# A change to a kernel

A Trainium2 kernel in raw Bass. Each change is traced through the code before it is run; then its result is given, and at the end why.

## The inputs

The reference program's inputs, by name, type and shape:

~~~text
L0_attn_x: float32 [16, 512, 128]
L0_attn_sf_w: float32 [128, 128]
L0_attn_sf_b: float32 [128]
L0_attn_mask: float32 [128, 128]
L0_attn_wq: float32 [128, 128]
L0_attn_bq: float32 [128]
L0_attn_wk: float32 [128, 128]
L0_attn_bk: float32 [128]
L0_attn_wv: float32 [128, 128]
L0_attn_bv: float32 [128]
L0_attn_wo: float32 [128, 128]
L0_attn_bo: float32 [128]
L0_attn_ff1_w: float32 [512, 128]
L0_attn_ff1_b: float32 [512]
L0_attn_ff2_w: float32 [128, 512]
L0_attn_ff2_b: float32 [128]
L0_attn_g1: float32 [128]
L0_attn_b1: float32 [128]
L0_attn_g2: float32 [128]
L0_attn_b2: float32 [128]
L0_attn_g3: float32 [128]
L0_attn_b3: float32 [128]
L0_ffn_wg: float32 [32, 128]
L0_ffn_w1: float32 [32, 128, 128]
L0_ffn_w2: float32 [32, 128, 128]
L0_ffn_w3: float32 [32, 128, 128]
L0_ffn_sw1: float32 [128, 128]
L0_ffn_sw2: float32 [128, 128]
L0_ffn_sw3: float32 [128, 128]
~~~

## The kernel

This version passes the check below. Parts that the changes do not touch are left out, as marked.

~~~python
from contextlib import ExitStack
import concourse.bass as bass
from concourse import mybir
FP32 = mybir.dt.float32
BF16 = mybir.dt.bfloat16
I32 = mybir.dt.int32
U32 = mybir.dt.uint32
ALU = mybir.AluOpType
ACT = mybir.ActivationFunctionType
AX = mybir.AxisListType.X
P = 128
NB, SEQ, D = 16, 512, 128
TILES = SEQ // P
# ... lines 14 to 17 left out
NTOK = NB * SEQ
# ... lines 19 to 22 left out
SLOTS = 20
# ... lines 24 to 32 left out
class Batch:
    def __init__(self, r, k, copies=2):
        self.r, self.k, self.copies = r, k, copies
        self.n = copies * r + k
        self.par = k % copies
        self.half = r + k // copies
    def shift(self, by):
        return Batch(self.r, self.k + by, self.copies)
    def live(self):
        return not isinstance(self.n, int) or 0 <= self.n < NB
def after(engine, semaphore, value):
    if isinstance(value, int) and value <= 0:
        return
    engine.wait_ge(semaphore, value)
def due(b, slot, at):
    sequence = b.shift(-(at // SLOTS))
    return sequence if at % SLOTS == slot and sequence.live() else None
# ... lines 50 to 62 stand in the diff
    x_v = x.rearrange("b (t p) d -> b p t d", p=P)
    out_v = out.rearrange("b (t p) d -> b p t d", p=P)
    slots = nc.dram_tensor("slots", [NE * CAP, ROW], FP32, kind="Internal").ap()
    slots_v = slots.rearrange("(e c p) r -> e p c r", p=P, c=CT)
    ysum = [nc.dram_tensor(f"ysum{i}", [NTOK + CAP, D], FP32, kind="Internal").ap() for i in range(2)]
    ysum_v = [y[0:NTOK, :].rearrange("(b t p) d -> b p t d", p=P, t=TILES) for y in ysum]
    z = nc.dram_tensor("z", [NTOK, D], FP32, kind="Internal").ap()
    z_v = z.rearrange("(b t p) d -> b p t d", p=P, t=TILES)
    xT = nc.dram_tensor("xT", [NB, D, SEQ], FP32, kind="Internal").ap()
    with ExitStack() as ctx:
        place = ctx
        def sb(name, shape, dt=FP32):
            return place.enter_context(nc.sbuf_tensor(name, shape, dt))
        def pair(name, shape, dt=FP32):
            return [sb(f"{name}_{i}", shape, dt) for i in range(2)]
        def sem(name):
            return ctx.enter_context(nc.semaphore(name))
        SFT, MASKT, SFW = sb("SFT", [P, D]), sb("MASKT", [P, D]), sb("SFW", [P, D])
        WQ, WK, WV, WO = sb("WQ", [P, D]), sb("WK", [P, D]), sb("WV", [P, D]), sb("WO", [P, D])
        FF1, FF2 = sb("FF1", [P, FFC * P]), sb("FF2", [P, FFC, D])
        WG = sb("WG", [P, NE])
        SW1, SW2, SW3 = sb("SW1", [P, D]), sb("SW2", [P, D]), sb("SW3", [P, D])
        SFB, BV, BO, FF2B = sb("SFB", [P, D]), sb("BV", [P, D]), sb("BO", [P, D]), sb("FF2B", [P, D])
        BQ, BK, BQS = sb("BQ", [P, 1]), sb("BK", [P, 1]), sb("BQS", [P, 1])
        G1, B1, G2, B2 = sb("G1", [P, 1]), sb("B1", [P, 1]), sb("G2", [P, 1]), sb("B2", [P, 1])
        G3, B3, FF1B = sb("G3", [P, 1]), sb("B3", [P, 1]), sb("FF1B", [P, FFC])
        IDENT = sb("IDENT", [P, P])
        CAUSAL = sb("CAUSAL", [P, 2 * P])
        EARLIER, ALLONE = sb("EARLIER", [P, P], BF16), sb("ALLONE", [P, P], BF16)
        NEGHALF, EPS, ZERO, STEP = (sb(n, [P, TILES]) for n in ("NEGHALF", "EPS", "ZERO", "STEP"))
        IOTA_I = sb("IOTA_I", [P, NE], I32)
# ... lines 94 to 100 stand in the diff
        X, X1B, XFB = pair("X", [P, TILES, D]), pair("X1B", [P, TILES, D]), pair("XFB", [P, TILES, D])
        X1 = sb("X1", [P, TILES, D])
        XM = sb("XM", [P, TILES, D])
        XS = sb("XS", [P, TILES, D])
        NORM_C, NORM_D = sb("NORM_C", [P, TILES, D]), sb("NORM_D", [P, TILES, D])
        NORM = [NORM_C, NORM_C, NORM_D]
        NORMT_C, NORMT_D = sb("NORMT_C", [P, SEQ]), sb("NORMT_D", [P, SEQ])
        NORMT = [NORMT_C, NORMT_C, NORMT_D]
        STATS = [sb(f"STATS{i}", [P, TILES, 6]) for i in range(4)]
        MV = [sb(f"MV{i}", [P, TILES, 2]) for i in range(4)]
        VE = [sb(f"VE{i}", [P, TILES]) for i in range(4)]
        RSTD = [sb(f"RSTD{i}", [P, TILES]) for i in range(4)]
        QF, KF = sb("QF", [P, SEQ]), sb("KF", [P, SEQ])
        QP = [sb(f"QP{i}", [P, SEQ], BF16) for i in range(3)]
# ... lines 115 to 152 left out
        dve_slots = sem("dve_slots")
        (xsf_ready, n1_ready, t1_done, n1T_ready, sf_done, x1_ready, x_used, n2_ready, t2_done,
         n2T_ready, q_done, q01_ready, qr_ready, q2_ready, q3_ready, k_done, k01_ready, kr_ready, k2_ready,
         k3_ready, v_done, v_ready) = (sem(n) for n in (
            "xsf_ready", "n1_ready", "t1_done", "n1T_ready", "sf_done", "x1_ready", "x_used",
# ... lines 158 to 164 left out
        (ct_done, ctT_ready, wo_done, xm_ready, xs_ready, n3_ready, t3_done, n3T_ready, ff2_done,
         xf_ready) = (sem(n) for n in ("ct_done", "ctT_ready", "wo_done", "xm_ready", "xs_ready", "n3_ready",
                                       "t3_done", "n3T_ready", "ff2_done", "xf_ready"))
        ff1_done, h1_ready = sem("ff1_done"), sem("h1_ready")
        (x2_ready, t4_done, x2T_ready, logits_done, lg_ready, rmax_ready, exs_ready, ex_ready, rz_ready,
         sw_ready, sel_ready, wm_ready, counts_done, pos_ready, carry_ready, rws_ready, row_ready,
         idx_ready) = (sem(n) for n in (
            "x2_ready", "t4_done", "x2T_ready", "logits_done", "lg_ready", "rmax_ready", "exs_ready", "ex_ready",
            "rz_ready", "sw_ready", "sel_ready", "wm_ready", "counts_done", "pos_ready", "carry_ready",
# ... lines 174 to 189 left out
        def _(sp):
            sp.dma_start(X[0][:, :, :], x_v[0]).then_inc(x_in[0], 16)
            for dst, src in consts[0::2]:
                sp.dma_start(dst, src).then_inc(const_in, 16)
            def iteration(b):
                c, e, nxt = b.shift(1), b.shift(-2), b.shift(2)
                if nxt.live() and not (isinstance(nxt.n, int) and nxt.n == 0):
                    after(sp, x_used, nxt.n - 1)
                    sp.dma_start(X[nxt.par][:, :, :], x_v[bass.ds(nxt.n, 1)].rearrange("o p t d -> (o p) t d")
                                 ).then_inc(x_in[nxt.par], 16)
                if e.live():
                    sp.wait_ge(x2_ready, e.n + 1)
                    sp.dma_start(ysum_v[0][bass.ds(e.n, 1)].rearrange("o p t d -> (o p) t d"),
                                 ROWS[e.par][:, :, 0:D]).then_inc(y_stored[e.par], 16)
                    sp.wait_ge(x2T_ready, e.n + 1)
                    sp.dma_start(xT[bass.ds(e.n, 1)].rearrange("o d t -> (o d) t"), X2T[:, :]).then_inc(xT_saved, 16)
                if c.live():
                    after(sp, sc_ready, SLOTS * (c.n - 1))
                    if isinstance(c.n, int) and c.n == 1:
                        sp.wait_ge(second_zeroed, 2)
                    for stack, parts, order, ready in (
                            (QS, QP, PARTS_Q, (q01_ready, q2_ready, q3_ready)),
                            (KS, KP, PARTS_K, (k01_ready, k2_ready, k3_ready))):
                        for part in range(3):
                            sp.wait_ge(ready[part], c.n + 1)
                            for at in range(NS):
                                if order[at] == part:
                                    sp.dma_start(
                                        stack[c.par][DH * at:DH * (at + 1), :, :],
# ... lines 219 to 225 stand in the diff
            nc.gpsimd.memset(CAUSAL[:, :], 1.0).then_inc(setup_pool, 1)
            nc.gpsimd.memset(EARLIER[:, :], 1.0).then_inc(setup_pool, 1)
            nc.gpsimd.memset(NEGHALF[:, :], -0.5).then_inc(setup_pool, 1)
            nc.gpsimd.memset(EPS[:, :], LN_EPS).then_inc(setup_pool, 1)
            nc.gpsimd.memset(ZERO[:, :], 0.0).then_inc(setup_pool, 1)
            nc.gpsimd.memset(STEP[:, :], float(SEQ)).then_inc(setup_pool, 1)
            nc.gpsimd.iota(IOTA_I[:, :], pattern=[[1, NE]], base=0, channel_multiplier=0).then_inc(setup_pool, 1)
            nc.gpsimd.iota(TOK_I[:, :], pattern=[[P, CT]], base=0, channel_multiplier=1).then_inc(setup_pool, 1)
            pool.wait_ge(setup_pool, 9)
            nc.gpsimd.affine_select(out=IDENT[:, :], in_=IDENT[:, :], compare_op=ALU.not_equal, fill=1.0, base=0,
                                    pattern=[[-1, P]], channel_multiplier=1).then_inc(setup_pool, 1)
            causal2 = CAUSAL[:, :].rearrange("p (a q) -> p a q", a=2)
            nc.gpsimd.affine_select(out=causal2, in_=causal2, compare_op=ALU.is_ge, fill=0.0, base=0,
                                    pattern=[[0, 2], [1, P]], channel_multiplier=-1).then_inc(setup_pool, 1)
            nc.gpsimd.affine_select(out=EARLIER[:, :], in_=EARLIER[:, :], compare_op=ALU.is_gt, fill=0.0, base=0,
# ... lines 241 to 270 left out
            def iteration(b):
                for s in range(SLOTS):
# ... lines 273 to 283 left out
                    if c := due(b, s, POOL_AT["x1b"]):
                        pool.wait_ge(x1_ready, c.n + 1)
# ... lines 286 to 309 left out
                    if d := due(b, s, POOL_AT["xs"]):
                        pool.wait_ge(xm_ready, d.n + 1)
# ... lines 312 to 316 left out
                    if e := due(b, s, POOL_AT["exs"]):
                        pool.wait_ge(rmax_ready, e.n + 1)
# ... lines 319 to 326 left out
                    if e := due(b, s, POOL_AT["wm"]):
                        pool.wait_ge(sel_ready, e.n + 1)
                        pool.wait_ge(sw_ready, e.n + 1)
                        nc.gpsimd.tensor_tensor(WM[:, :, :], SW[:, :, :], SEL[:, 0:TILES, :], ALU.mult
                                                ).then_inc(wm_ready, 1)
                    if f := due(b, s, POOL_AT["row"]):
                        pool.wait_ge(rws_ready, f.n + 1)
                        nc.gpsimd.tensor_tensor(ROWS[f.par][:, :, W_AT:W_AT + NE], WM[:, :, :],
                                                RWS[:, :].unsqueeze(2).to_broadcast([P, TILES, NE]),
                                                ALU.mult).then_inc(row_ready, 1)
                        after(pool, tok_next, f.n)
                        nc.gpsimd.tensor_tensor(ROWS[f.par][:, :, ID_AT], TOK[:, 0:TILES], ZERO[:, :], ALU.add
                                                ).then_inc(row_ready, 1)
# ... lines 340 to 351 stand in the diff
            nc.vector.memset(CARRY[:, :], 0.0).then_inc(setup_dve, 1)
            nc.vector.memset(O[:, :], 0.0).then_inc(setup_dve, 1)
            nc.vector.memset(QS[0][:, :, :], 0.0).then_inc(setup_dve, 1)
            dve.wait_ge(setup_pool, SETUP_POOL)
            for i in range(2):
                nc.vector.memset(VONE[i][:, :, :, DH:DH + 1], 1.0).then_inc(setup_dve, 1)
            dve.wait_ge(setup_dve, 1)
# ... lines 359 to 372 stand in the diff
            def normalise(i, dst, src, b):
                dve.wait_ge(rstd_ready[i], b.n + 1)
                for t in range(TILES):
                    last = nc.vector.tensor_scalar(dst[:, t, 0:D], src[:, t, :], MV[i][:, t, 0:1],
                                                   RSTD[i][:, t:t + 1], ALU.subtract, ALU.mult)
                return last
            def tiles(psum):
                return psum[:, :].rearrange("p (t d) -> p t d", t=TILES)
            def mask_group(b, s):
                hg, j = divmod(s, 5)
                dve.wait_ge(sc_ready, SLOTS * b.n + s + 1)
                if j == 0:
                    after(dve, pv_done, 4 * b.n + hg - 1)
                src = SC[:, 2 * (s % 2):2 * (s % 2) + 2, :]
                dst = ATT[hg % 2][:, j, :, :]
# ... lines 388 to 398 left out
            def context(b, hg, step):
                lc = LC[:, :].rearrange("p (t h r) -> p t h r", t=TILES, h=4)
                if step == 0:
                    dve.wait_ge(ot_done, 4 * b.n + hg + 1)
                    return nc.vector.tensor_scalar(DEN[:, :, :], lc[:, :, :, DH], SUM_EPS, None, ALU.add)
                if step == 1:
                    return nc.vector.reciprocal(RDEN[:, :, :], DEN[:, :, :])
                dst = CTX[:, :, 4 * DH * hg:4 * DH * (hg + 1)].rearrange("p t (h c) -> p t h c", h=4)
                if hg == 0:
                    after(dve, ct_done, b.n)
                nc.vector.tensor_tensor(dst, lc[:, :, :, 0:DH],
                                        RDEN[:, :, :].unsqueeze(3).to_broadcast([P, TILES, 4, DH]),
                                        ALU.mult).then_inc(ctx_ready, 1)
                return None
            def iteration(b):
# ... lines 414 to 440 stand in the diff
                        nc.vector.tensor_tensor(
# ... lines 442 to 496 stand in the diff
                        dve.wait_ge(ex_ready, e.n + 1)
                        last = nc.vector.tensor_reduce(ZSUM[:, :], EX[:, :, :], AX, ALU.add)
                    if e := due(b, s, DVE_AT["group_eq"]):
                        last = nc.vector.tensor_tensor(
                            NEG[:, :, :].rearrange("p (t g) m -> p t g m", t=TILES),
                            GI[:, :, 0:TOPG].unsqueeze(2).to_broadcast([P, TILES, GROUPS, TOPG]),
                            IOTA_E[:, 0:GROUPS].unsqueeze(1).unsqueeze(3).to_broadcast([P, TILES, GROUPS, TOPG]),
                            ALU.not_equal)
# ... lines 505 to 511 stand in the diff
                        last = nc.vector.scalar_tensor_tensor(
                            out=ML[:, :, :].rearrange("p t (g m) -> p (t g) m", g=GROUPS),
                            in0=LEFT[:, :].unsqueeze(2).to_broadcast([P, TILES * GROUPS, GE]), scalar=-1e30,
# ... lines 515 to 525 stand in the diff
                        for t in range(TILES):
                            last = nc.vector.tensor_tensor(
                                EQE[:, t, :, :],
                                IX[:, t, 0:TOPK].unsqueeze(1).to_broadcast([P, NE, TOPK]),
                                IOTA_E[:, :].unsqueeze(2).to_broadcast([P, NE, TOPK]), ALU.is_equal)
                    if e := due(b, s, DVE_AT["sel"]):
                        after(dve, row_ready, 2 * e.n)
# ... lines 533 to 550 stand in the diff
                        last = nc.vector.tensor_tensor(PB[:, :, :], POS[:, :, :],
                                                       SLOT0[:, :].unsqueeze(1).to_broadcast([P, TILES, NE]),
                                                       ALU.add)
                    if f := due(b, s, DVE_AT["rws"]):
                        after(dve, row_ready, 2 * f.n)
# ... lines 556 to 578 stand in the diff
                return y[first:last, :].rearrange("(c p) d -> p c d", p=P)
            fills = [(slots_v[i], FILL[:, :, :]) for i in range(NE)]
            fills += [(rows_of(ysum[1], i * CAP, (i + 1) * CAP), FILL[:, :, 0:D]) for i in range(WHOLE)]
            fills += [(rows_of(ysum[1], WHOLE * CAP, NTOK), FILL[:, 0:(NTOK - WHOLE * CAP) // P, 0:D])]
            fills += [(rows_of(y, NTOK, NTOK + CAP), FILL[:, :, 0:D]) for y in ysum]
            assert len(fills) == FILLS
            for dst, src in consts[1::2]:
                act.dma_start(dst, src).then_inc(const_in, 16)
            act.wait_ge(setup_dve, SETUP_DVE - 1)
            act.wait_ge(const_in, CONST_IN)
            nc.scalar.mul(BQS[:, :], BQ[:, :], DH ** -0.5).then_inc(setup_act, 1)
            def relu_group(b, s):
                hg, j = divmod(s, 5)
                act.wait_ge(relu_dve, SLOTS * b.n + s + 1)
                if j == 0:
                    after(act, pv_done, 4 * b.n + hg - 1)
                src = SC[:, 2 * (s % 2):2 * (s % 2) + 2, :]
                dst = ATT[hg % 2][:, j, :, :]
# ... lines 597 to 603 left out
            def save_context(b, hg):
                act.wait_ge(pv_done, 4 * b.n + hg + 1)
                after(act, ot_done, 4 * b.n + hg)
                nc.scalar.copy(OSB[:, :], O[:, :]).then_inc(o_saved, 1)
            def iteration(b):
                for s in range(SLOTS):
# ... lines 610 to 614 left out
                    for hg in range(4):
                        if q := due(b, s, ACT_AT["save"] + 5 * hg):
                            save_context(q, hg)
# ... lines 618 to 657 left out
                                             scale=G3[:, :]).then_inc(n3T_ready, 1)
                    for i in range(FFC):
                        if d := due(b, s, ACT_AT["h1"][i]):
                            act.wait_ge(ff1_done, FFC * d.n + i + 1)
                            if i == 0:
                                after(act, ff2_done, d.n)
                            nc.scalar.activation(H1[:, i, :], (LB, LC)[i % 2][:, :], ACT.Relu, bias=FF1B[:, i:i + 1]
                                                 ).then_inc(h1_ready, 1)
                    if e := due(b, s, ACT_AT["x2T"]):
                        act.wait_ge(t4_done, e.n + 1)
                        after(act, logits_done, e.n)
                        after(act, xT_saved, 16 * e.n)
                        nc.scalar.copy(X2T[:, :], LC[:, :]).then_inc(x2T_ready, 1)
                    if e := due(b, s, ACT_AT["exp"]):
# ... lines 672 to 678 stand in the diff
            pe.wait_ge(setup_pool, SETUP_POOL)
            pe.wait_ge(const_in, CONST_IN)
            LA_USERS = {"t1": (n1T_ready, 1, 1), "logits": (lg_ready, 1, 1), "sf": (x1_ready, 1, 1),
                        "t2": (n2T_ready, 1, 1), "q": (q01_ready, 1, 1), "k": (k01_ready, 1, 1),
                        "v": (v_ready, 1, 1), "counts": (pos_ready, 1, 1)}
            LB_USERS = {"ct": (ctT_ready, 1, 1), "wo": (xm_ready, 1, 1),
                        "t3": (n3T_ready, 1, 1), "ff2": (xf_ready, 1, 1)}
            LC_USERS = {"t4": (x2T_ready, 1, 1)}
            LC_USERS.update({f"by_token_{hg}": (ctx_ready, 4, hg + 1) for hg in range(4)})
            for i in range(FFC):
                (LB_USERS, LC_USERS)[i % 2][f"ff1_{i}"] = (h1_ready, FFC, i + 1)
            def start_of(user):
                if user.startswith("by_token"):
                    return PE_AT["by_token"] + 5 * int(user[-1])
                at = PE_AT[user.split("_")[0]]
                return at[int(user[-1]) if user.startswith("ff1") else 0] if isinstance(at, tuple) else at
            def bank_read(users, user, sequence):
                start = start_of(user)
                others = sorted((name for name in users if name != user),
                                key=lambda name: (start - start_of(name)) % SLOTS)
# ... lines 699 to 712 left out
            def scores(b, s):
                hg, j = divmod(s, 5)
                if s == 0:
                    pe.wait_ge(stack_in[b.par], STACKED * (b.half + 1))
                after(pe, relu_act, SLOTS * b.n + s - 1)
# ... lines 718 to 722 left out
                for i in range(2):
                    head = 4 * hg + 2 * (j % 2) + i
# ... lines 725 to 729 left out
                    else:
                        block(4 * hg + 2 * i, bank + i, 0, 2)
                        last = block(4 * hg + 2 * i + 1, bank + i, 2 * P, 2)
                last.then_inc(sc_ready, 1)
            def context(b, hg, key):
                pe.wait_ge(relu_act, SLOTS * b.n + 5 * hg + (2, 4, 5, 4)[key])
                if key == 0:
                    pe.wait_ge(v_ready, b.n + 1)
                    after(pe, o_saved, 4 * b.n + hg)
                a = ATT[hg % 2]
                for i in range(4):
                    if key == 0:
                        att = a[:, i // 2, i % 2, :]
                    elif key == 1:
                        att = a[:, 2 + i // 2, i % 2, P:512]
                    elif key == 2:
                        att = a[:, 4, i // 2, 2 * P * (i % 2):2 * P * (i % 2 + 1)]
                    else:
                        att = a[:, 2 + i // 2, i % 2, 0:P]
                    last = nc.tensor.matmul(O[32 * i:32 * i + DH + 1, key * P:SEQ], VONE[b.par][:, key, 4 * hg + i, :],
                                            att, start=key == 0, stop=key == 2)
                if key == 2:
                    last.then_inc(pv_done, 1)
            def context_by_token(b, hg):
                pe.wait_ge(o_saved, 4 * b.n + hg + 1)
                bank_read(LC_USERS, f"by_token_{hg}", b)
                transposes(LC, lambda t: OSB[:, t * P:(t + 1) * P]).then_inc(ot_done, 1)
            def iteration(b):
                for s in range(SLOTS):
                    if b.live():
                        scores(b, s)
                    for key in (0, 1, 3, 2):
                        for hg in range(4):
                            if q := due(b, s, PE_AT["pv"][key] + 5 * hg):
                                context(q, hg, key)
                    for hg in range(4):
                        if q := due(b, s, PE_AT["by_token"] + 5 * hg):
                            context_by_token(q, hg)
# ... lines 768 to 822 left out
                        bank_read(LC_USERS, "t4", e)
                        transposes(LC, lambda t: ROWS[e.par][:, t, 0:D]).then_inc(t4_done, 1)
                    if e := due(b, s, PE_AT["logits"]):
                        pe.wait_ge(x2T_ready, e.n + 1)
                        bank_read(LA_USERS, "logits", e)
                        by_token(LA, X2T, WG[:, :], NE).then_inc(logits_done, 1)
                    if e := due(b, s, PE_AT["counts"]):
                        pe.wait_ge(sel_ready, e.n + 1)
                        bank_read(LA_USERS, "counts", e)
                        nc.tensor.matmul(LA[:, 0:(TILES + 1) * NE], EARLIER[:, :],
                                         SEL[:, :, :].rearrange("p t e -> p (t e)"), start=True, stop=False)
                        for t in range(1, TILES + 1):
                            for before in range(t):
                                last = nc.tensor.matmul(LA[:, t * NE:(t + 1) * NE], ALLONE[:, :],
# ... lines 837 to 843 stand in the diff
        W1, W2, W3 = pair("W1", [P, D]), pair("W2", [P, D]), pair("W3", [P, D])
        LIST = pair("LIST", [P, CT, ROW])
        WCOL = pair("WCOL", [P, CT])
        IDS = pair("IDS", [P, CT], I32)
        XE, SH, HT = pair("XE", [P, SEQ]), pair("SH", [P, SEQ]), pair("HT", [P, SEQ])
        XSH = sb("XSH", [P, SEQ])
        OUTB, ZB = pair("OUTB", [P, CT, D]), sb("ZB", [P, TILES, D])
        list_in = [sem("list_in0"), sem("list_in1")]
        held = sem("held")
        added = [sem("added0"), sem("added1")]
        xsh_in, z_stored, tr_done, xe_ready, h1_done, h_done, silu_done, ht_ready, ffn_done, out_saved, ids_ready = (
            sem(n) for n in ("xsh_in", "z_stored", "tr_done", "xe_ready", "eh1_done", "h_done", "silu_done",
                             "ht_ready", "ffn_done", "out_saved", "ids_ready"))
        PAIRS = NE // 2
# ... lines 858 to 865 left out
        def run_pairs(engine, pair_of):
            pair_of(0, True, False)
            with engine.Fori(1, PAIRS - 1) as p:
# ... lines 869 to 871 left out
        def _(sp):
            for i in range(2):
                sp.wait_ge(rows_sent[i], SENT * NB // 2)
                sp.wait_ge(y_stored[i], 16 * NB // 2)
            sp.wait_ge(xT_saved, 16 * NB)
            def store_z(p):
                sp.wait_ge(out_saved, (p + 1) * NCH)
                sp.dma_start(z_v[bass.ds(p, 1)].rearrange("o p t d -> (o p) t d"), ZB[:, :, :]).then_inc(z_stored, 16)
            def pair_of(p, first, last):
                for q in range(2):
                    e = p * 2 + q
                    after(sp, out_saved, (p - 1) * NCH + 4 * q + 3)
                    sp.dma_start(LIST[q][:, :, :], slots_v[bass.ds(e, 1)].rearrange("o p c r -> (o p) c r")
                                 ).then_inc(list_in[q], 16)
                    sp.dma_start(WCOL[q][:, :].unsqueeze(2),
                                 slots_v[bass.ds(e, 1), :, :, bass.ds(e + W_AT, 1)].rearrange(
                                     "o p c r -> (o p) c r"), allow_slow_non_contiguous=True).then_inc(list_in[q], 16)
                    for dst, src in ((W1, w1), (W3, w3), (W2, w2)):
                        sp.dma_start(dst[q][:, :], src[bass.ds(e, 1)].rearrange("o i j -> (o i) j")
# ... lines 891 to 893 left out
                sp.dma_start(XSH[:, :], xT[bass.ds(p, 1)].rearrange("o d t -> (o d) t")).then_inc(xsh_in, 16)
                if last:
                    store_z(p)
            run_pairs(sp, pair_of)
        @block.gpsimd
        def _(pool):
            def pair_of(p, first, last):
                for q in range(2):
# ... lines 902 to 904 left out
                    for k, (who, tile0, n) in enumerate(CHUNKS):
                        if who != q:
                            continue
                        if k % 4 < 2:
                            pool.wait_ge(out_saved, p * NCH + k + 1 + k % 4)
                            after(pool, held, p * 4 + q * 2 + k % 4)
                            nc.gpsimd.tensor_tensor(POOL_HOLD[:, :], ZERO[:, :], ZERO[:, :], ALU.add).then_inc(held, 1)
# ... lines 912 to 1021 left out
        place = final_scope
# ... lines 1023 to 1032 left out
        def run_last(engine, step, lag):
            for b in range(DEPTH):
                step(Batch(0, b, DEPTH))
            with engine.Fori(1, NB // DEPTH) as r:
                for k in range(DEPTH):
                    step(Batch(r, k, DEPTH))
            for b in range(NB, NB + lag):
                step(Batch(0, b, DEPTH))
        @block.sync
        def _(sp):
            for q in range(2):
                sp.wait_ge(added[q], ADDED * PAIRS)
            sp.wait_ge(z_stored, 16 * PAIRS)
            def load(b):
                after(sp, res_ready, b.n - DEPTH + 1)
                for dst, src in ((Y0, ysum_v[0]), (Y1, ysum_v[1]), (Z, z_v)):
                    sp.dma_start(dst[b.par][:, :, :], src[bass.ds(b.n, 1)].rearrange("o p t d -> (o p) t d")
                                 ).then_inc(y_in[b.par], 16)
            run_last(sp, load, 0)
        @block.gpsimd
        def _(pool):
            def step(b):
# ... lines 1055 to 1066 left out
            run_last(pool, step, 2)
        @block.vector
        def _(dve):
            def step(b):
# ... lines 1071 to 1096 left out
            run_last(dve, step, 3)
        @block.scalar
        def _(act):
# ... lines 1100 to 1104 left out
            for stored in out_stored:
                act.wait_ge(stored, 16 * NB // DEPTH)
# ... lines 1107 to 1109 left out
def kernel(**inputs):
# ... lines 1111 to 1134 left out
    args.append(nc.dram_tensor("out_0_dram", (NB, SEQ, D), _mybir.dt.float32, kind="ExternalOutput").ap())
# ... lines 1136 to 1138 left out
~~~

## The check

Each version is built for the chip and then run in the instruction-level simulator with its race detector on. The run must end, and the outputs must be finite and agree with the reference within bounds. A version can fail by a data race, a semaphore race, a deadlock, NaN or inf, wrong values, a read of memory that it has not written, or a refusal by the build. The simulator fills memory that was never written with NaN and refuses most reads of bytes that still belong to an earlier tile. The race detector takes semaphore waits and drains, with what follows from them, as order. Queue order serves between TensorE's matmuls and transposes, except in the row-tile case below; on another engine it does not order a compute instruction's write after an earlier compute instruction's read, whatever the distance. It also counts as data races, when nothing orders them, two engines on one PSUM bank and 32-partition quadrant, reads included; two matmuls from different row tiles of one tiling mode into one bank and quadrant; and two Pool instructions in which different Q7 cores both read or both write the same 16 partitions, the cores being counted from each operand's start partition. A wait on an engine's compute instruction covers its earlier compute instructions. Most reads of SBUF or PSUM bytes last written under another tensor's name are refused, padding included.

## Change 1, to the kernel above

~~~diff
--- before.py
+++ after.py
@@ -50,13 +50,8 @@
 def done_before(sequence, at, other):
     count = sequence.n - (other - at) // SLOTS
     return min(count, NB) if isinstance(count, int) else count
-def run_sequences(engine, iteration):
-    for b in range(-2, 6):
-        iteration(Batch(0, b))
-    with engine.Fori(3, NB // 2 - 1) as r:
-        iteration(Batch(r, 0))
-        iteration(Batch(r, 1))
-    for b in range(NB - 2, NB + 4):
+def run_sequences(iteration):
+    for b in range(-2, NB + 4):
         iteration(Batch(0, b))
 def build(nc, x, sfT, maskT, wqT, wkT, wvT, woT, ff1T, ff2T, sf_b, bq, bk, bv, bo, ff1_b, ff2_b,
           g1, b1, g2, b2, g3, b3, wgT, w1, w2, w3, sw1, sw2, sw3, out):
@@ -94,7 +89,7 @@
         IOTA_E, SLOT0 = sb("IOTA_E", [P, NE]), sb("SLOT0", [P, NE])
         TOK_I, TOK = sb("TOK_I", [P, CT], I32), sb("TOK", [P, CT])
         FILL = sb("FILL", [P, CT, ROW])
-        TICK, HOLD, POOL_HOLD = sb("TICK", [P, 1]), sb("HOLD", [P, 9]), sb("POOL_HOLD", [P, TILES])
+        TICK, POOL_HOLD = sb("TICK", [P, 1]), sb("POOL_HOLD", [P, TILES])
         HOLDS = pair("HOLDS", [P, 1])
         seq_scope = ExitStack()
         place = seq_scope
@@ -219,7 +214,7 @@
                                         parts[part][:, :].rearrange_multi_partition(
                                             "(d h) t -> d h t", d=DH).to_physical()
                                     ).then_inc(stack_in[c.par], 16)
-            run_sequences(sp, iteration)
+            run_sequences(iteration)
         @seq_block.gpsimd
         def _(pool):
             nc.gpsimd.memset(IDENT[:, :], 0.0).then_inc(setup_pool, 1)
@@ -340,12 +335,10 @@
                     for at in range(TILES * TOPK):
                         if f := due(b, s, POOL_AT["scatter"][at]):
                             scatter(f, at)
-            run_sequences(pool, iteration)
+            run_sequences(iteration)
         @seq_block.vector
         def _(dve):
             ticks = [0]
-            def base(b):
-                return (b.n + 2) * SLOTS
             nc.vector.memset(FILL[:, :, :], 0.0).then_inc(setup_dve, 1)
             nc.vector.memset(ALLONE[:, :], 1.0).then_inc(setup_dve, 1)
             nc.vector.memset(SEL[:, :, :], 0.0).then_inc(setup_dve, 1)
@@ -359,14 +352,11 @@
             nc.vector.tensor_scalar(FILL[:, :, ID_AT], TOK[:, :], float(NTOK), None, ALU.add).then_inc(setup_dve, 1)
             dve.wait_ge(const_in, CONST_IN)
             nc.vector.tensor_tensor(SFW[:, :], SFT[:, :], MASKT[:, :], ALU.mult).then_inc(setup_dve, 1)
-            def hold(place):
-                nc.vector.memset(HOLD[:, place:place + 1], 0.0)
             def stats(i, src):
                 for t in range(TILES):
                     last = nc.vector.bn_stats(STATS[i][:, t, :], src[:, t, :])
                 return last
             def aggregate(i):
-                hold(i)
                 for t in range(TILES):
                     last = nc.vector.bn_aggr(MV[i][:, t, :], STATS[i][:, t, :])
                 last.then_inc(aggr_done[i], 1)
@@ -414,27 +404,28 @@
                 for s in range(SLOTS):
                     if b.live():
                         mask_group(b, s)
-                    after(dve, dve_slots, base(b) + s)
-                    last = None
+                    after(dve, dve_slots, ticks[0])
+                    last, owed = None, False
                     if c := due(b, s, DVE_AT["stats0"]):
                         dve.wait_ge(x_in[c.par], 16 * (c.half + 1))
                         last = stats(0, X[c.par])
                     if c := due(b, s, DVE_AT["norm0"]):
                         after(dve, t2_done, c.n)
                         normalise(0, NORM[0], X[c.par], c).then_inc(n1_ready, 1)
-                        last = None
+                        owed, last = owed or last is not None, None
                     if c := due(b, s, DVE_AT["x1"]):
                         dve.wait_ge(sf_done, c.n + 1)
                         dve.wait_ge(xsf_ready, c.n + 1)
                         nc.vector.tensor_tensor(X1[:, :, :], tiles(LA), X1[:, :, :], ALU.add
                                                        ).then_inc(x1_ready, 1)
-                        last = None
+                        owed, last = owed or last is not None, None
                     if c := due(b, s, DVE_AT["stats1"]):
+                        dve.wait_ge(x1_ready, c.n + 1)
                         last = stats(1, X1)
                     if c := due(b, s, DVE_AT["norm1"]):
                         dve.wait_ge(t1_done, c.n + 1)
                         normalise(1, NORM[1], X1, c).then_inc(n2_ready, 1)
-                        last = None
+                        owed, last = owed or last is not None, None
                     if c := due(b, s, DVE_AT["v_out"]):
                         dve.wait_ge(v_done, c.n + 1)
                         after(dve, pv_done, 4 * (c.n - 1))
@@ -442,55 +433,57 @@
                             VONE[c.par][:, :, :, 0:DH], LA[:, :].rearrange("p (t h c) -> p t h c", t=TILES, h=NH),
                             BV[:, :].rearrange("p (h c) -> p h c", h=NH).unsqueeze(1).to_broadcast(
                                 [P, TILES, NH, DH]), ALU.add).then_inc(v_ready, 1)
-                        last = None
+                        owed, last = owed or last is not None, None
                     for step, name in enumerate(("den", "rden", "ctx")):
                         for hg in range(4):
                             if q := due(b, s, DVE_AT[name] + 5 * hg):
-                                last = context(q, hg, step)
+                                owed, last = owed or last is not None, context(q, hg, step)
                     if d := due(b, s, DVE_AT["xm"]):
                         dve.wait_ge(wo_done, d.n + 1)
                         dve.wait_ge(x_used, d.n + 1)
                         after(dve, xs_ready, d.n)
                         nc.vector.tensor_tensor(XM[:, :, :], tiles(LB), X1B[d.par][:, :, :], ALU.add
                                                        ).then_inc(xm_ready, 1)
-                        last = None
+                        owed, last = owed or last is not None, None
                     if d := due(b, s, DVE_AT["stats2"]):
+                        dve.wait_ge(xm_ready, d.n + 1)
                         last = stats(2, XM)
                     if d := due(b, s, DVE_AT["norm2"]):
                         after(dve, t3_done, d.n)
                         normalise(2, NORM[2], XM, d).then_inc(n3_ready, 1)
-                        last = None
+                        owed, last = owed or last is not None, None
                     if d := due(b, s, DVE_AT["xf"]):
                         dve.wait_ge(ff2_done, d.n + 1)
                         dve.wait_ge(xs_ready, d.n + 1)
                         nc.vector.tensor_tensor(XS[:, :, :], tiles(LB), XS[:, :, :], ALU.add
                                                        ).then_inc(xf_ready, 1)
-                        last = None
+                        owed, last = owed or last is not None, None
                     if e := due(b, s, DVE_AT["stats3"]):
+                        dve.wait_ge(xf_ready, e.n + 1)
                         last = stats(3, XS)
                     if e := due(b, s, DVE_AT["norm3"]):
                         after(dve, rows_sent[e.par], SENT * e.half)
                         after(dve, y_stored[e.par], 16 * e.half)
                         normalise(3, ROWS[e.par], XS, e).then_inc(x2_ready, 1)
-                        last = None
+                        owed, last = owed or last is not None, None
                     if e := due(b, s, DVE_AT["lg"]):
                         dve.wait_ge(logits_done, e.n + 1)
                         nc.vector.tensor_copy(LG[:, :, :], LA[:, 0:TILES * NE].rearrange(
                             "p (t e) -> p t e", t=TILES)).then_inc(lg_ready, 1)
-                        last = None
+                        owed, last = owed or last is not None, None
                     if e := due(b, s, DVE_AT["group_max"]):
+                        dve.wait_ge(lg_ready, e.n + 1)
                         nc.vector.tensor_reduce(GM[:, :, :], LG[:, :, :].rearrange(
                             "p t (g m) -> p (t g) m", g=GROUPS), AX, ALU.max)
                         after(dve, exs_ready, e.n)
                         nc.vector.tensor_reduce(RMAX[:, :], LG[:, :, :], AX, ALU.max
                                                        ).then_inc(rmax_ready, 1)
-                        last = None
+                        owed, last = owed or last is not None, None
                     if e := due(b, s, DVE_AT["group_top"]):
-                        hold(4)
+                        dve.wait_ge(rmax_ready, e.n + 1)
                         for t in range(TILES):
                             last = nc.vector.max(GM8[:, t, :], GM[:, t, :])
                     if e := due(b, s, DVE_AT["group_idx"]):
-                        hold(5)
                         for t in range(TILES):
                             last = nc.vector.max_index(GI[:, t, :], GM8[:, t, :], GM[:, t, :])
                     if e := due(b, s, DVE_AT["ex_sum"]):
@@ -505,7 +498,7 @@
                     if e := due(b, s, DVE_AT["rz"]):
                         after(dve, sw_ready, e.n)
                         nc.vector.reciprocal(RZ[:, :], ZSUM[:, :]).then_inc(rz_ready, 1)
-                        last = None
+                        owed, last = owed or last is not None, None
                     if e := due(b, s, DVE_AT["group_left"]):
                         last = nc.vector.tensor_reduce(LEFT[:, :], NEG[:, :, :], AX, ALU.min)
                     if e := due(b, s, DVE_AT["masked"]):
@@ -515,11 +508,9 @@
                             in1=LG[:, :, :].rearrange("p t (g m) -> p (t g) m", g=GROUPS),
                             op0=ALU.mult, op1=ALU.add)
                     if e := due(b, s, DVE_AT["top"]):
-                        hold(6)
                         for t in range(TILES):
                             last = nc.vector.max(M8[:, t, :], ML[:, t, :])
                     if e := due(b, s, DVE_AT["top_idx"]):
-                        hold(7)
                         for t in range(TILES):
                             last = nc.vector.max_index(IX[:, t, :], M8[:, t, :], ML[:, t, :])
                     if e := due(b, s, DVE_AT["top_eq"]):
@@ -533,18 +524,19 @@
                         after(dve, counts_done, e.n)
                         nc.vector.tensor_reduce(SEL[:, 0:TILES, :], EQE[:, :, :, :], AX, ALU.max
                                                        ).then_inc(sel_ready, 1)
-                        last = None
+                        owed, last = owed or last is not None, None
                     if f := due(b, s, DVE_AT["pos"]):
                         dve.wait_ge(counts_done, f.n + 1)
                         nc.vector.tensor_tensor(
                             POS[:, :, :], LA[:, 0:TILES * NE].rearrange("p (t e) -> p t e", t=TILES),
                             CARRY[:, :].unsqueeze(1).to_broadcast([P, TILES, NE]), ALU.add)
                         nc.vector.tensor_copy(TOTAL[:, :], LA[:, TILES * NE:(TILES + 1) * NE]).then_inc(pos_ready, 1)
-                        last = None
+                        owed, last = owed or last is not None, None
                     if f := due(b, s, DVE_AT["weight_sum"]):
                         dve.wait_ge(wm_ready, f.n + 1)
                         last = nc.vector.tensor_reduce(WS[:, :], WM[:, :, :], AX, ALU.add)
                     if f := due(b, s, DVE_AT["over"]):
+                        dve.wait_ge(pos_ready, f.n + 1)
                         nc.vector.tensor_tensor(CARRY[:, :], CARRY[:, :], TOTAL[:, :], ALU.add)
                         nc.vector.tensor_scalar(WSE[:, :], WS[:, :], SUM_EPS, None, ALU.add)
                         nc.vector.tensor_scalar(OVER[:, :, :], POS[:, :, :], float(CAP), FAR, ALU.is_ge, ALU.mult)
@@ -556,23 +548,25 @@
                         nc.vector.reciprocal(RWS[:, :], WSE[:, :]).then_inc(rws_ready, 1)
                         last = nc.vector.tensor_tensor(PO[:, :, :], PB[:, :, :], OVER[:, :, :], ALU.add)
                     if f := due(b, s, DVE_AT["chosen"]):
+                        dve.wait_ge(sel_ready, f.n + 1)
                         last = nc.vector.tensor_tensor(PV[:, :, :], PO[:, :, :], SEL[:, 0:TILES, :], ALU.mult)
                     if f := due(b, s, DVE_AT["slots8"]):
-                        hold(8)
                         for t in range(TILES):
                             last = nc.vector.max(D8[:, t, :], PV[:, t, :])
                     if f := due(b, s, DVE_AT["idx"]):
                         nc.vector.tensor_scalar(IDX[f.par][:, :, :], D8[:, :, 0:TOPK], 1.0, None,
                                                        ALU.subtract).then_inc(idx_ready, 1)
-                        last = None
+                        owed, last = owed or last is not None, None
                     for i in range(4):
                         if q := due(b, s, DVE_AT[f"aggr{i}"]):
                             aggregate(i)
-                            last = None
-                    if last is None:
+                            owed, last = owed or last is not None, None
+                    if last is None and owed:
                         last = nc.vector.memset(TICK[:, :], 0.0)
-                    last.then_inc(dve_slots, 1)
-            run_sequences(dve, iteration)
+                    if last is not None:
+                        last.then_inc(dve_slots, 1)
+                        ticks[0] += 1
+            run_sequences(iteration)
         @seq_block.scalar
         def _(act):
             def rows_of(y, first, last):
@@ -672,7 +666,7 @@
                         act.wait_ge(exs_ready, e.n + 1)
                         after(act, sw_ready, e.n)
                         nc.scalar.activation(EX[:, :, :], EXS[:, :, :], ACT.Exp).then_inc(ex_ready, 1)
-            run_sequences(act, iteration)
+            run_sequences(iteration)
         @seq_block.tensor
         def _(pe):
             pe.wait_ge(setup_dve, SETUP_DVE)
@@ -837,7 +831,7 @@
                                                         SEL[:, before, :], start=False,
                                                         stop=t == TILES and before == t - 1)
                         last.then_inc(counts_done, 1)
-            run_sequences(pe, iteration)
+            run_sequences(iteration)
         seq_scope.close()
         experts_scope = ExitStack()
         place = experts_scope
~~~

### Trace

1. The diff, hunk by hunk.
 - `run_sequences` drops its `engine` argument and its `Fori`. It becomes `for b in range(-2, NB + 4)`.
 - `HOLD` [P, 9] goes. `TICK`, `POOL_HOLD` and `HOLDS` stay.
 - Calls on sp, pool, dve, act and pe become `run_sequences(iteration)`.
 - `base`, `hold` and the memset in front of `bn_aggr` go.
 - The slot wait becomes `after(dve, dve_slots, ticks[0])`, with a new flag `owed`. A slot increments `dve_slots` only under a condition.
 - DVE waits are added before `stats1` (x1_ready), `stats2` (xm_ready), `stats3` (xf_ready), `group_max` (lg_ready), `group_top` (rmax_ready), `over` (pos_ready) and `chosen` (sel_ready).
 - `hold(4)` to `hold(8)` go.

2. Is the trip set unchanged? Before: -2..5, then r = 3..6 with k = 0, 1 gives n = 6..13, then 14..19. After: -2..19. `Batch(0, b)` gives n = b, par = b % 2, half = b // 2. For n = 6 both forms give par 0 and half 3; for n = 13, par 1 and half 6. All are integers, so `live()` now tests every trip; in the loop it returned True. For b = 6..13 a shift of +2 reaches at most 15, and a shift backwards stays at 0 or above for the live parts printed. At b = 19, `nxt` is 21 and is skipped, as before. At b = 0, c.n == 1 takes `second_zeroed`, as before. The sets match.

3. Do the integer waits hold? `after` drops a value of 0 or less, and a semaphore starts at 0, so such a wait was already met. `done_before` clamps with `min(count, NB)`; only the tail, already unrolled, needs that. All five printed callers of `run_sequences` pass one argument, so no call breaks.

4. How does the tick count behave? In a slot with one unsignalled op, such as `stats0`, `last` is set, the instruction increments `dve_slots`, and `ticks[0]` goes 0 to 1. The next slot waits for 1. A slot with only `norm0` has last None and owed False: no increment, and the count stays. A slot with `stats0` and then `norm0` has owed True and last None: `memset(TICK)` increments. A slot with a signalled op and then an unsignalled one increments on the latter. The total waited for always equals the increments already issued above it on DVE, so the wait cannot hang. Only DVE increments and waits in the printed lines.

5. Does `owed, last = owed or last is not None, context(q, hg, step)` lose a tick? Python evaluates the left item first, from the old `last`. If `ctx` returns None after a `den` in the slot, owed is True and TICK is issued. If `den` or `rden` is returned, the tick is on a later instruction, and a wait on it covers the earlier ones. Nothing is dropped. Two TICK memsets write the same bytes, but a later slot first waits for the earlier memset's increment.

6. No `last` that reaches `last.then_inc(dve_slots, 1)` already carries an increment: each signalled op sets None, `rws` ends on PO, and `aggregate` resets it. The build sees one increment per instruction.

7. Which DVE results are now signalled without a tick and read on DVE? The Trainium skill's Vector engine page says a same-engine read after write without a semaphore can be stale, so each needs a wait.
 - X1: `x1` increments x1_ready; `stats1` now waits c.n + 1. `norm1` waits rstd_ready[1], which follows aggr_done[1].
 - XM and XS: xm_ready and xf_ready before stats2 and stats3; norm2 and norm3 wait their rstd_ready.
 - LG: lg_ready before `group_max`; `masked` comes after `group_top`, which has waited for rmax_ready, later on DVE than lg.
 - GM, RMAX: the second reduce increments rmax_ready, so that wait covers GM too.
 - POS, TOTAL: `tensor_copy(TOTAL...)` increments pos_ready; `over` waits for it before its CARRY, PB and OVER work.
 - SEL: `chosen` waits sel_ready f.n + 1.
 - MV: `normalise` waits rstd_ready, whose producer needs the aggregate.
 n1..n3, v, ctx, rz, row and idx outputs have no printed DVE reader in this block.

8. Do unsignalled producers still reach their readers? STATS to `aggregate`, DEN to `rden`, RDEN to `ctx`, GM8 to `group_idx`, GI to `group_eq`, NEG to `group_left`, LEFT to `masked`, ML, M8, IX, EQE, ZSUM to `rz`, WS to `over`, PB and OVER to PO, PO to `chosen`, PV, D8: each producer's slot ticks by step 4, and the reader's later slot waits for the full count. Pairs sharing a slot had no order before either, so the passing layout keeps them apart.

9. Could a write after an earlier read lose its order? Queue order does not count. The sharpest case is CARRY: `pos` reads it unticked, and `over` writes it after `pos_ready >= f.n + 1`. The copy that increments stands behind the read, so that closes. RDEN: `ctx(hg)` reads it, `rden(hg + 1)` writes it. `den(hg + 1)` comes between, or in the same slot ahead of ctx, where owed gives TICK; the wait of `rden` covers either.

10. XM: `norm2(d-1)` reads, `xm(d)` writes. PE's t3 must wait for n3_ready and PE's LB users are ordered, and numerous ticks lie between too. ZSUM, EQE, D8 and STATS are rewritten about 20 slots after their unticked readers. In between come ticks of stats, den, rden and routing steps. For EQE, `masked` and `top` of the next sequence tick before `top_eq`. DVE_AT is not printed; within one sequence the order follows from the dependence chain, but between sequences it rests on those numbers.

11. Can an added wait deadlock? Each waits for an increment of the same sequence that stands earlier on DVE: x1 before stats1, group_max before group_top, pos before over, sel before chosen. None waits on a later instruction.

12. What did the holds protect? They wrote only HOLD, nothing printed reads it, and columns 0..8 match the removed calls. With the slot wait in place, `bn_aggr`, `max` and `max_index` still see landed inputs. The last hold, `hold(8)`, precedes `max(D8)`, whose PV comes from `chosen`, a ticking op.

13. Setup: CARRY was covered by the first slot ticks; IOTA_E and SLOT0 are Pool's, covered by `dve.wait_ge(setup_pool, SETUP_POOL)`. Now the first tick is on the first unsignalled op, behind all setup on DVE. `aggr0` waits for it, long before `pos` or `group_eq`. Engines elsewhere wait on setup_dve, unchanged.

14. Weighing: no fault is established. The riskiest new access is `chosen` reading SEL, with `over` rewriting CARRY beside it. They are closed by `dve.wait_ge(sel_ready, f.n + 1)` and `dve.wait_ge(pos_ready, f.n + 1)`. What remains is hidden slot numbers and any unseen use of `HOLD` or `dve_slots`. The forecast is a pass.

Verdict before the run: it passes the check (chance of passing: 86 in 100).

### Result

The version passed the check. It also gave the right result on a Trainium2 chip.

## Why change 1 passed

A near version failed with a data race:

~~~text
RaceCondition: Single-core race (core 0)
READ(STATS0) without proper synchronization with prior op WRITE(STATS0) which is DVE instruction #36, but this READ is only synchronized with DVE instructions through #35.
Prior Instruction I-1591 : DVE BNStats wait:S[x_in1]>=16 out=[dt.float32@STATS0_set:[[24, 128], [1, 6]]] in=[dt.float32@X_1_set:[[512, 128], [1, 128]]] 
Current Instruction I-1598 : DVE BNStatsAggregate wait:S[dve_slots]>=2 out=[dt.float32@MV0_set:[[8, 128], [1, 2]]] in=[dt.float32@STATS0_set:[[24, 128], [1, 6]]] 
~~~

From that version to this one (the hunks that bear on the fault; 11 others are left out):

~~~diff
--- before.py
+++ after.py
@@ -90,5 +90,5 @@
         TOK_I, TOK = sb("TOK_I", [P, CT], I32), sb("TOK", [P, CT])
         FILL = sb("FILL", [P, CT, ROW])
-        POOL_HOLD = sb("POOL_HOLD", [P, TILES])
+        TICK, POOL_HOLD = sb("TICK", [P, 1]), sb("POOL_HOLD", [P, TILES])
         HOLDS = pair("HOLDS", [P, 1])
         seq_scope = ExitStack()
@@ -406,5 +406,5 @@
                         mask_group(b, s)
                     after(dve, dve_slots, ticks[0])
-                    last = None
+                    last, owed = None, False
                     if c := due(b, s, DVE_AT["stats0"]):
                         dve.wait_ge(x_in[c.par], 16 * (c.half + 1))
@@ -434,9 +434,9 @@
                             BV[:, :].rearrange("p (h c) -> p h c", h=NH).unsqueeze(1).to_broadcast(
                                 [P, TILES, NH, DH]), ALU.add).then_inc(v_ready, 1)
-                        last = None
+                        owed, last = owed or last is not None, None
                     for step, name in enumerate(("den", "rden", "ctx")):
                         for hg in range(4):
                             if q := due(b, s, DVE_AT[name] + 5 * hg):
-                                last = context(q, hg, step)
+                                owed, last = owed or last is not None, context(q, hg, step)
                     if d := due(b, s, DVE_AT["xm"]):
                         dve.wait_ge(wo_done, d.n + 1)
@@ -557,9 +557,11 @@
                         nc.vector.tensor_scalar(IDX[f.par][:, :, :], D8[:, :, 0:TOPK], 1.0, None,
                                                        ALU.subtract).then_inc(idx_ready, 1)
-                        last = None
+                        owed, last = owed or last is not None, None
                     for i in range(4):
                         if q := due(b, s, DVE_AT[f"aggr{i}"]):
                             aggregate(i)
-                            last = None
+                            owed, last = owed or last is not None, None
+                    if last is None and owed:
+                        last = nc.vector.memset(TICK[:, :], 0.0)
                     if last is not None:
                         last.then_inc(dve_slots, 1)
~~~

The easiest place to break was a slot where an unsignalled op is followed by a signalled one. `stats0` sets `last`, and a later branch clears it. In the near version, nothing then increments `dve_slots`, `ticks[0]` stays put, and the next slot's wait covers nothing new. The message shows this. `bn_stats` I-1591 wrote STATS0 as DVE #36, and `bn_aggr` I-1598 read it with only `dve_slots>=2` as its printed wait. By the message, that read is ordered only through DVE #35. The message does not name the op that cleared `last`. It was likely `v_out`.

This version keeps the debt with `owed, last = owed or last is not None, None` and pays it with `if last is None and owed:` and a memset of TICK. That memset stands behind the stats on DVE, so its increment covers them. The kernel before the change issued TICK in every slot whose `last` was None. Slots without a debt now skip it, and named waits such as `dve.wait_ge(x1_ready, c.n + 1)` cover the signalled results read on DVE.

The deciding rule is that a DVE read of a DVE result needs a semaphore wait or an explicit drain between the two. The message shows it, and the Trainium skill's Vector engine page says that the DRAIN after every DVE op does not make a same-engine read after write safe. The near version on a chip: not run.

The trace in hindsight. The forecast was right. Step 4 decided it: it ran a slot with `stats0` and then `norm0`, and found that the memset of TICK increments. Step 5 added the tuple order for `context`, and step 7 matched the signalled results with their new waits. Steps 8, 9, 10, 12 and 13 lean on DVE_AT, which is not printed. The pass settles their doubts about distance for the checker: no reported race on STATS, EQE, RDEN, ZSUM or CARRY. The chip run gave the right result but does not prove each order.

To carry over. When a per-slot completion tick becomes conditional, check every branch that clears the pending instruction: an unsignalled write made earlier in the same slot must still be followed by an increment that its reader waits for, or by an explicit drain ahead of that reader. Check too that each result which lost its tick is covered by another wait or an explicit drain before it is read on the same engine.
